# A change to a kernel

A Trainium2 kernel in raw Bass for eight cores. Each change is traced through the code before it is run; then its result is given, and at the end why.

## The inputs

The reference program's inputs, by name, type and shape, before any split over the cores:

~~~text
L0_attn_hidden_states: float32 [8, 2048, 2048]
L0_attn_Wq: float32 [2048, 2048]
L0_attn_Wk: float32 [2048, 2048]
L0_attn_Wv: float32 [2048, 2048]
L0_attn_Wb: float32 [2048, 2048]
L0_attn_Wo: float32 [2048, 2048]
L0_ffn_W_g: float32 [8192, 2048]
L0_ffn_W_u: float32 [8192, 2048]
L0_ffn_W_d: float32 [2048, 8192]
~~~

## The kernel

This version passes the check below. Parts that the changes do not touch are left out, as marked.

~~~python
import contextlib
import numpy as np
import concourse.bass as bass
import concourse.mybir as mybir
# ... lines 5 to 10 stand in the diff
AX = mybir.AxisListType
S = 2048
D = 2048
FH = 8192
NG = 4
NT = 4
# ... lines 17 to 34 stand in the diff
    def dram(name, shape, dt, kind="Internal"):
        return nc.dram_tensor(name, shape, dt, kind=kind).ap()
    x_h = dram("x", [S, D], F32, "ExternalInput")
    xt_h = dram("xt", [NT, 128, NDC * 512], F32, "ExternalInput")
    wa_h = dram("wa", [20, 128, NDC * 512], F32, "ExternalInput")
    wf_h = dram("wf", [NSTRIP, 128, 2048], F32, "ExternalInput")
    mask_h = dram("maskb", [128, 512], F32, "ExternalInput")
    ident_h = dram("ident", [128, 128], F32, "ExternalInput")
    y_h = dram("y", [S, D], F32, "ExternalOutput")
# ... lines 44 to 52 stand in the diff
            return nc.alloc_sbuf_tensor_at(name, [128, cols], dt, offset=offset)
        def sem(name):
            return stack.enter_context(nc.semaphore(name))
        wbuf = [at(f"w_{i}", 8192, BF16, A0 + i * 16384) for i in range(6)]
        xt = [at(f"xt_{i}", 8192, BF16, B0 + i * 16384) for i in range(2)]
        q_sb = [at(f"q_{i}", 2048, BF16, C0 + i * 4096) for i in range(2)]
        k_sb = [at(f"k_{i}", 2048, BF16, C0 + 8192 + i * 4096) for i in range(2)]
        u_sb = [at(f"u_{i}", 2048, BF16, C0 + 16384 + i * 4096) for i in range(2)]
        ost = at("ost", 2048, BF16, C0 + 24576)
# ... lines 62 to 86 stand in the diff
        banks = pb + pr
        s_const = sem("const_in")
# ... lines 89 to 93 left out
        s_ost = sem("o_out")
        s_ot = [sem(f"o_in{i}") for i in range(2)]
# ... lines 96 to 102 stand in the diff
        s_so = [sem(f"strip_out{i}") for i in range(2)]
        s_gu = [sem(f"gu_in{i}") for i in range(NRING)]
        s_wd = [sem(f"wd_in{i}") for i in range(4)]
        s_acc = [sem(f"acc_in{i}") for i in range(8)]
        s_y = [sem(f"y_out{i}") for i in range(8)]
        t_proj = sem("proj_mm")
        t_kt = sem("k_transposed")
        t_att = sem("att_mm")
        t_o = sem("o_mm")
# ... lines 112 to 118 stand in the diff
        v_kt = sem("k_tok_done")
        v_mask = sem("att_masked")
        v_o = sem("o_evac")
        v_st = sem("state_evac")
        v_wo = sem("wo_added")
        v_var = sem("ln1_var")
        v_nmr = sem("ln1_nmr")
        v_vr2 = sem("rms_var")
# ... lines 127 to 132 stand in the diff
        v_var2 = sem("ln2_var")
        v_nmr2 = sem("ln2_nmr")
# ... lines 135 to 137 left out
        a_sg = sem("strip_signed")
        a_sd = sem("ln1_sd")
        a_h = sem("h_done")
# ... lines 141 to 149 stand in the diff
            return s - s // 16 + 1
        def n_consumed(i):
# ... lines 152 to 159 stand in the diff
            def load_x(m):
                if m >= 2:
                    e.wait_ge(t_proj, 16 * (m - 1))
                    e.wait_ge(s_xsp[m % 2], 16)
                for c in range(4):
                    cs = slice(c * 2048, (c + 1) * 2048)
                    e.dma_start(xt[m % 2][:, cs], xt_h[m][:, cs]).then_inc(s_x[m % 2], 16)
            def load_w(i):
                if i >= 6:
                    e.wait_ge(t_proj, n_consumed(i - 6))
                for c in range(4):
# ... lines 171 to 176 stand in the diff
                if i == 0:
                    e.dma_start(mask[:, :], mask_h[:, :]).then_inc(s_const, 16)
                    e.dma_start(ident[:, :], ident_h[:, :]).then_inc(s_const, 16)
            load_x(1)
            load_w(4)
# ... lines 182 to 189 stand in the diff
                e.wait_ge(v_o, 4 * (m + 1))
                e.dma_start(so[t][:, g * 2048:(g + 1) * 2048], ost[:, :]).then_inc(s_ost, 16)
            def load_o(t):
                if t < 2:
                    e.wait_ge(t_proj, 16 * (NM - 1 + t))
                else:
                    e.wait_ge(t_wo, 16 * (t - 1))
                e.wait_ge(s_ost, 16 * (13 + t))
                e.dma_start(ot[t % 2][:, :], so[t]).then_inc(s_ot[t % 2], 16)
            def load_xin(b):
# ... lines 200 to 213 stand in the diff
                    e.dma_start(sis[ps * 1024:(ps + 1) * 1024].rearrange("(b p) -> p b", p=128),
                                iscol[:, ps * 8:(ps + 1) * 8]).then_inc(s_is, 16)
                e.wait_ge(s_is, 16 * (ps + 1))
                if ps:
                    e.wait_ge(v_g, 128)
# ... lines 219 to 249 stand in the diff
                    e.wait_ge(t_wo, 4 * NB)
                    e.wait_ge(s_h[b % 2], 16 * (b // 2 + 1))
# ... lines 252 to 259 stand in the diff
                    e.dma_start(sx[m], xt[m % 2][:, :]).then_inc(s_xsp[m % 2], 16)
                if 3 <= m < NM - 1:
                    t = (m + 1) % NT
                    e.wait_ge(t_proj, 16 * m)
                    e.wait_ge(s_xsp[t % 2], 16 * (t // 2 + 1))
# ... lines 265 to 270 stand in the diff
            load_o(1)
            for b in range(NB):
                if b == 2:
                    store_o(NM - 1)
# ... lines 275 to 277 left out
                if b + 2 < NB:
                    load_xin(b + 2)
                if b == 9:
                    share_is(0)
# ... lines 282 to 337 stand in the diff
                    for j in range(4):
                        bank = pr[j]
                        cs = slice(j * 512, (j + 1) * 512)
                        e.wait_ge(t_proj, n_proj(m, w, j))
                        if w == 0:
                            e.activation(q_sb[par][:, cs], bank[:, :], AF.Identity).then_inc(a_q, 1)
                        elif w == 1:
# ... lines 345 to 352 stand in the diff
            for b in range(NB):
# ... lines 354 to 357 left out
                e.activation(stats[:, c + 26:c + 27], stats[:, c + 25:c + 26], AF.Sqrt,
                             bias=stats[:, 88:89]).then_inc(a_sd, 1)
                e.wait_ge(v_nmr, b + 1)
                e.activation(xin[par][:, :], xin[par][:, :], AF.Identity,
                             bias=stats[:, c + 28:c + 29], scale=stats[:, c + 27:c + 28],
                             ).then_inc(a_h, 1)
# ... lines 364 to 373 stand in the diff
                e.wait_ge(a_z, b + 1)
                if b >= 2:
# ... lines 376 to 404 stand in the diff
                blk = g * 4 + w
                if j == 0:
                    if blk:
                        e.wait_ge(s_w[blk % 6], n_w(blk))
# ... lines 409 to 418 left out
                for dc in range(NDC):
                    if w < 2:
                        mm = e.matmul(pr[j][:, :],
# ... lines 422 to 424 left out
                    else:
                        mm = e.matmul(pr[j][:, :],
# ... lines 427 to 429 left out
                mm.then_inc(t_proj, 1)
# ... lines 431 to 478 left out
            def out_proj(b, dg):
# ... lines 480 to 487 left out
                for fc in range(NDC):
                    mm = e.matmul(pr[dg][:, :],
# ... lines 490 to 492 left out
                mm.then_inc(t_wo, 1)
            def transpose_xq(b):
                e.wait_ge(a_xq, b + 1)
                for half in range(2):
                    bank = pb[(b % 2) * 2 + half]
                    if b >= 2:
                        e.wait_ge(v_tr, 2 * (b - 2) + half + 1)
                    for d in range(8):
                        dc = half * 8 + d
                        mm = e.transpose(bank[:, :].bitcast(BF16)[:, d * 128:(d + 1) * 128],
                                         xqt[b % 2][:, dc * 128:(dc + 1) * 128], ident[:, :])
                    mm.then_inc(t_tr, 1)
# ... lines 505 to 513 left out
            for b in range(NB):
                for dg in range(4):
                    out_proj(b, dg)
                    if b < 2:
# ... lines 518 to 520 left out
                        else:
                            scan_b(NM - 1, i // 2)
                if b == 2:
                    e.wait_ge(v_o, 4 * NM)
# ... lines 525 to 580 stand in the diff
                e.wait_ge(t_kt, s + 1)
# ... lines 582 to 589 left out
                e.tensor_tensor(att[:, :], ps_att[:, :], mask[:, :], op=ALU.mult).then_inc(v_mask, 1)
            def scan_b(m, c):
                s = m * 4 + c
                e.wait_ge(t_o, s + 1)
                if c == 0 and m:
                    e.wait_ge(s_ost, 16 * m)
# ... lines 596 to 600 left out
            def mean_var(src, c, var_sem):
                e.drain()
                for i in range(4):
                    e.bn_stats(stats[:, c + i * 6:c + (i + 1) * 6], src[:, i * 512:(i + 1) * 512])
                e.drain()
                e.bn_aggr(stats[:, c + 24:c + 26], stats[:, c:c + 24]).then_inc(var_sem, 1)
            def scale_shift(c, nmr_sem):
                e.reciprocal(stats[:, c + 27:c + 28], stats[:, c + 26:c + 27])
                e.drain()
                e.tensor_scalar(stats[:, c + 28:c + 29], stats[:, c + 24:c + 25],
                                stats[:, c + 27:c + 28], -1.0,
                                op0=ALU.mult, op1=ALU.mult).then_inc(nmr_sem, 1)
            def ln1_add(b, dg):
                cs = slice(dg * 512, (dg + 1) * 512)
                x = xin[b % 2]
                e.wait_ge(t_wo, b * 4 + dg + 1)
                if dg == 0:
                    e.wait_ge(s_xin[b % 2], 16 * (b // 2 + 1))
                e.tensor_tensor(x[:, cs], x[:, cs], pr[dg][:, :], op=ALU.add).then_inc(v_wo, 1)
            def ln1_stats(b):
# ... lines 621 to 624 left out
                e.tensor_scalar(stats[:, c + 29:c + 30], stats[:, c + 25:c + 26],
                                stats[:, c + 27:c + 28], stats[:, c + 27:c + 28],
                                op0=ALU.mult, op1=ALU.mult).then_inc(v_vr2, 1)
            def ln1_scales(b):
# ... lines 629 to 632 left out
                e.drain()
                e.reciprocal(stats[:, c + 32:c + 33], stats[:, c + 31:c + 32])
                e.drain()
                e.tensor_scalar_mul(stats[:, c + 33:c + 34], stats[:, c + 32:c + 33],
                                    127.0).then_inc(v_sc, 1)
                e.wait_ge(a_sd2, b + 1)
                e.reciprocal(stats[:, c + 34:c + 35], stats[:, c + 30:c + 31])
                e.drain()
                e.tensor_scalar(iscol[:, b:b + 1], stats[:, c + 31:c + 32],
                                stats[:, c + 34:c + 35], 1.0 / 127.0,
                                op0=ALU.mult, op1=ALU.mult).then_inc(v_is, 1)
            def evac_xq(b):
                for half in range(2):
# ... lines 646 to 660 stand in the diff
            e.memset(stats[:, 91:92], -MAGIC).then_inc(v_set, 1)
            for m in range(NM):
                par = m % 2
                for i in range(16):
                    if i >= 12:
                        j = i - 12
                        cs = slice(j * 512, (j + 1) * 512)
                        e.wait_ge(t_proj, n_proj(m, 3, j))
                        e.wait_ge(a_b, m * 4 + j + 1)
                        e.tensor_tensor(u_sb[par][:, cs], u_sb[par][:, cs], pr[j][:, :],
                                        op=ALU.mult).then_inc(v_u, 1)
# ... lines 672 to 692 left out
            for b in range(2, NB):
                for dg in range(4):
                    ln1_add(b, dg)
# ... lines 696 to 739 stand in the diff
                sync_program(e)
# ... lines 741 to 753 left out
def _attention_weights(wq, wk, wb, wv, wo):
    out = np.empty((20, 128, NDC * 512), np.float32)
    for g in range(NG):
        for i, w in enumerate((wq, wk, wb, wv)):
            blk = w[:, g * 512:(g + 1) * 512]
            if i < 2:
                out[g * 4 + i] = blk.reshape(NDC, 128, 4, 128).transpose(1, 2, 0, 3).reshape(128, -1)
            else:
                out[g * 4 + i] = blk.reshape(NDC, 128, 512).transpose(1, 0, 2).reshape(128, -1)
    for dg in range(4):
        out[16 + dg] = wo[:, dg * 512:(dg + 1) * 512].reshape(NDC, 128, 512).transpose(
# ... lines 765 to 776 stand in the diff
    def host(a):
        return np.asarray(a, dtype=np.float32)
    x = host(L0_attn_hidden_states)
    shared = {
# ... lines 781 to 783 left out
        "maskb": np.ascontiguousarray(np.tile(np.triu(np.ones((128, 128), np.float32)), (1, 4))),
# ... lines 785 to 793 left out
~~~

## The check

Each version is built for the chip and then run in the instruction-level simulator with its race detector on. The run must end, and the outputs must be finite and agree with the reference within bounds. A version can fail by a data race, a semaphore race, a deadlock, NaN or inf, wrong values, a read of memory that it has not written, or a refusal by the build. The simulator fills memory that was never written with NaN and refuses most reads of bytes that still belong to an earlier tile. The race detector takes semaphore waits and drains, with what follows from them, as order. Queue order serves between TensorE's matmuls and transposes, except in the row-tile case below; on another engine it does not order a compute instruction's write after an earlier compute instruction's read, whatever the distance. It also counts as data races, when nothing orders them, two engines on one PSUM bank and 32-partition quadrant, reads included; two matmuls from different row tiles of one tiling mode into one bank and quadrant; and two Pool instructions in which different Q7 cores both read or both write the same 16 partitions, the cores being counted from each operand's start partition. A wait on an engine's compute instruction covers its earlier compute instructions. Most reads of SBUF or PSUM bytes last written under another tensor's name are refused, padding included.

## Change 1, to the kernel above

~~~diff
--- before.py
+++ after.py
@@ -5,6 +5,7 @@
 from concourse.bass_utils import run_bass_kernel_spmd
 F32 = mybir.dt.float32
 BF16 = mybir.dt.bfloat16
+F16 = mybir.dt.float16
 FP8 = mybir.dt.float8e4
 AF = mybir.ActivationFunctionType
 ALU = mybir.AluOpType
@@ -17,18 +18,20 @@
 NM = NG * NT
 NB = S // 128
 NDC = D // 128
-NQ = 4
+NE = 8
 NSTRIP = 192
-NRING = 8
+NUNIT = NSTRIP // 2
+NSA = 76
+NRING = 3
 LN_EPS = 1e-5
 RMS_EPS = 1e-8
 MAGIC = 12582912.0
 A0 = 4608
 B0 = A0 + 6 * 16384
 C0 = B0 + 2 * 16384
-D0 = C0 + 31 * 1024
+D0 = C0 + 36 * 1024
 E0 = D0 + 20 * 1024
-F0 = E0 + 7 * 1024
+F0 = E0 + 3 * 1024
 W_SLOT_OF_ACC = (4, 5, 0, 1)
 def build():
     nc = bass.Bass("TRN2", target_bir_lowering=False, dynamic_dma_scratch_size=4096)
@@ -44,9 +47,10 @@
     sx = dram("sx", [NT, 128, NDC * 512], BF16)
     so = dram("so", [NT, 128, NDC * 512], BF16)
     sh = dram("sh", [S, D], F32)
-    sxq = dram("sxq", [8, 128, NDC * 128], BF16)
+    sxq = dram("sxq", [4, 128, 8 * 512], F16)
     sis = dram("sis", [S], F32)
-    w8 = dram("w8", [NSTRIP, 128, 1024], BF16)
+    w8g = dram("w8g", [64, 128, 7 * 512], BF16)
+    w8d = dram("w8d", [32, 128, 4 * 512], BF16)
     stack = contextlib.ExitStack()
     with stack:
         def at(name, cols, dt, offset):
@@ -62,25 +66,35 @@
         ktok = at("ktok", 512, BF16, C0 + 28672)
         att = at("att", 512, BF16, C0 + 29696)
         st_sb = at("st", 512, BF16, C0 + 30720)
-        strip_f = [at(f"stripf_{i}", 2048, F32, D0 + i * 8192) for i in range(2)]
-        strip_8 = [at(f"strip8_{i}", 2048, FP8, D0 + 16384 + i * 2048) for i in range(2)]
+        strip_f = [at(f"stripf_{i}", 2048, F32, F0 + i * 8192) for i in range(2)]
+        s8 = [at(f"s8_{i}", 7168, FP8, F0 + 16384 + i * 7168) for i in range(2)]
         mask = at("mask", 512, BF16, E0)
         ident = at("ident_sb", 128, BF16, E0 + 1024)
         stats = at("stats", 96, F32, E0 + 1536)
         iscol = at("iscol", 16, F32, E0 + 2048)
-        isbc = at("isbc", 1024, F32, E0 + 3072)
+        isbc = at("isbc", 1024, F32, D0 + 16384)
         ot = [at(f"ot_{i}", 8192, BF16, B0 + i * 16384) for i in range(2)]
         xin = [at(f"xin_{i}", 2048, F32, F0 + i * 8192) for i in range(2)]
         zb = at("zb", 2048, F32, F0 + 16384)
         xqt = [at(f"xqt_{i}", 2048, BF16, F0 + 24576 + i * 4096) for i in range(2)]
-        xqs = [at(f"xqs_{i}", 2048, BF16, C0 + 16384 + i * 4096) for i in range(2)]
-        xq = at("xq", 16384, BF16, A0 + 2 * 16384)
+        xqs = [at(f"xqs_{i}", 2048, F16, C0 + 28672 + i * 4096) for i in range(2)]
+        xq = [[at(f"xq_{k}{n}", 4096, F16, A0 + (2 + k) * 16384 + n * 8192) for n in range(2)]
+              for k in range(2)]
+        sum_t1 = at("sum_t1", 4096, F16, D0)
+        sum_t2 = at("sum_t2", 4096, F16, D0 + 8192)
+        sum_t4 = at("sum_t4", 4096, F16, C0)
+        sum_t3 = xq[0][1]
         acc = [at(f"acc_{i}", 2048, F32, A0 + W_SLOT_OF_ACC[i // 2] * 16384 + (i % 2) * 8192)
                for i in range(8)]
-        p_sb = at("p", 16384, BF16, B0)
-        gu_w = [at(f"gu_{i}", 2048, FP8, C0 + i * 2048) for i in range(NRING)]
-        wd_w = [at("wd_0", 8192, FP8, C0 + 24576 - 8192)] + [
-            at(f"wd_{i}", 8192, FP8, F0 + (i - 1) * 8192) for i in range(1, 4)]
+        p_sb = at("p", 8192, BF16, B0)
+        wd_w = [at(f"wd_{i}", 4096, FP8, B0 + 16384 + i * 4096) for i in range(4)]
+        p1_sb = at("p1", 512, F32, C0 + 8192)
+        u2_sb = at("u2", 512, F32, C0 + 10240)
+        u3_sb = at("u3", 512, F32, C0 + 12288)
+        gu_w = [at(f"gu_{i}", 7168, FP8, C0 + 14336 + i * 7168) for i in range(NRING)]
+        products = ((0, xq[0][0], 0), (5, sum_t2, 1), (1, sum_t3, 2), (2, xq[1][0], 0),
+                    (4, sum_t1, 3), (3, sum_t4, 2), (6, xq[1][1], 3))
+        quad_out = ((0, 0), (1, 1), (1, 0), (0, 1))
         pb = [stack.enter_context(nc.psum_tensor(f"pb{i}", [128, 512], F32)) for i in range(4)]
         ps_att, ps_o, ps_st = pb[0], pb[1], pb[2]
         pr = [stack.enter_context(nc.psum_tensor(f"pr{i}", [128, 512], F32)) for i in range(4)]
@@ -96,7 +110,7 @@
         s_xin = [sem(f"xrow_in{i}") for i in range(2)]
         s_h = [sem(f"h_out{i}") for i in range(2)]
         s_xqs = [sem(f"xq_out{i}") for i in range(2)]
-        s_xqr = sem("xq_in")
+        s_xqr = [sem(f"xq_in{i}") for i in range(2)]
         s_is = sem("is_out")
         s_isb = sem("is_in")
         s_si = [sem(f"strip_in{i}") for i in range(2)]
@@ -112,7 +126,7 @@
         t_st = sem("state_mm")
         t_wo = sem("wo_mm")
         t_tr = sem("xq_transposed")
-        t_gu = sem("gu_mm")
+        t_gu = sem("gu_product")
         t_d = sem("down_mm")
         v_set = sem("consts_set")
         v_u = sem("u_done")
@@ -127,6 +141,10 @@
         v_sc = sem("quant_scale")
         v_is = sem("dequant_scale")
         v_tr = sem("xq_evac")
+        v_t = sem("xq_sums")
+        v_u2 = sem("u2_done")
+        v_u3 = sem("u3_done")
+        v_c22 = sem("c22_taken")
         v_g = sem("g_scaled")
         v_p = sem("p_done")
         v_acc = sem("acc_added")
@@ -141,9 +159,11 @@
         a_sd2 = sem("rms_sd")
         a_z = sem("z_done")
         a_xq = sem("xq_tok")
+        a_p1 = sem("p1_copied")
         a_silu = sem("silu_done")
         a_sd3 = sem("ln2_sd")
         a_y = sem("y_done")
+        g_s = [sem(f"signs_summed{i}") for i in range(4)]
         def n_proj(m, w, j):
             return (m * 4 + w) * 4 + j + 1
         def n_state(s):
@@ -152,8 +172,12 @@
             return n_proj((i // 4) * NT + NT - 1, i % 4, 3)
         def n_w(i):
             return 64 * (i // 6 + (1 if i % 6 else 0))
-        def ffn_bank(qq, fc, k):
-            return banks[(1 if qq == 0 and fc == 0 else fc % 2) * 4 + k]
+        def ffn_bank(is_u, k):
+            return banks[(0 if is_u else 4) + k]
+        def down_bank(tb, dg):
+            return banks[(0 if tb % 2 else 4) + dg]
+        def strips_due(m, i):
+            return min(NSA, ((m - 1) * 12 + i + 1) * NSA // 166)
         def wo_slot(dg):
             return (16 + dg) % 6
         def gpsimd_program(e):
@@ -171,6 +195,25 @@
                     cs = slice(c * 2048, (c + 1) * 2048)
                     e.dma_start(wbuf[i % 6][:, cs], wa_h[i][:, cs],
                                 ).then_inc(s_w[i % 6] if i else s_w0[c], 16)
+            def unit(n):
+                s = s8[n % 2]
+                ei, r = n // 12, n % 12
+                e.wait_ge(a_sg, 2 * n + 2)
+                if r >= 8:
+                    e.dma_start(w8d[ei * 4 + r - 8], s[:, 0:4096].bitcast(BF16),
+                                ).then_inc(s_so[n % 2], 16)
+                    return
+                a11, a21, a12, a22, s1, s2, s4 = (s[:, i * 1024:(i + 1) * 1024] for i in range(7))
+                done = ei * 8 + r + 1
+                e.tensor_tensor(s1, a21, a22, op=ALU.add, saturate=False).then_inc(g_s[0], 1)
+                e.wait_ge(g_s[0], done)
+                e.tensor_tensor(s2, s1, a11, op=ALU.subtract, saturate=False).then_inc(g_s[1], 1)
+                e.tensor_tensor(a21, a11, a21, op=ALU.subtract, saturate=False).then_inc(g_s[2], 1)
+                e.wait_ge(g_s[1], done)
+                e.tensor_tensor(s4, a12, s2, op=ALU.subtract, saturate=False).then_inc(g_s[3], 1)
+                e.wait_ge(g_s[2], done)
+                e.wait_ge(g_s[3], done)
+                e.dma_start(w8g[ei * 8 + r], s[:, :].bitcast(BF16)).then_inc(s_so[n % 2], 16)
             load_x(0)
             for i in range(4):
                 load_w(i)
@@ -182,8 +225,16 @@
             load_w(5)
             load_x(2)
             load_x(3)
-            for i in range(6, 20):
-                load_w(i)
+            units = 0
+            for m in range(1, NM):
+                for w in range(4):
+                    while units < strips_due(m, min(w * 4 + 3, 11)) // 2:
+                        unit(units)
+                        units += 1
+                    if m % 4 == 3 and m + 3 + w < 20:
+                        load_w(m + 3 + w)
+            for n in range(units, NUNIT):
+                unit(n)
         def sync_program(e):
             def store_o(m):
                 g, t = m // NT, m % NT
@@ -200,14 +251,19 @@
                 if b >= 2:
                     e.wait_ge(s_h[b % 2], 16 * (b // 2))
                     e.wait_ge(a_z, b - 1)
-                    e.wait_ge(v_sc, b - 1)
+                else:
+                    e.wait_ge(a_sg, NSA)
                 e.dma_start(xin[b % 2][:, :], x_h[b * 128:(b + 1) * 128, :]).then_inc(s_xin[b % 2], 16)
             def store_h(b):
                 e.wait_ge(a_h, b + 1)
                 e.dma_start(sh[b * 128:(b + 1) * 128, :], xin[b % 2][:, :]).then_inc(s_h[b % 2], 16)
             def store_xq(b):
                 e.wait_ge(v_tr, 2 * (b + 1))
-                e.dma_start(sxq[b - 8], xqs[b % 2][:, :]).then_inc(s_xqs[b % 2], 16)
+                cs = slice((b % 4) * 128, (b % 4 + 1) * 128)
+                for k in range(2):
+                    e.dma_start(sxq[k * 2 + b // 4 - 2].rearrange("p (d s) -> p d s", d=8)[:, :, cs],
+                                xqs[b % 2][:, k * 1024:(k + 1) * 1024].rearrange(
+                                    "p (d s) -> p d s", d=8)).then_inc(s_xqs[b % 2], 16)
             def share_is(ps):
                 e.wait_ge(v_is, 8 * (ps + 1))
                 with nc.allow_non_contiguous_dma(reason="1024 scales"):
@@ -219,31 +275,32 @@
                 e.dma_start(isbc[:, :], sis[ps * 1024:(ps + 1) * 1024].partition_broadcast(128),
                             ).then_inc(s_isb, 16)
             def load_gu(n):
-                q, i = (n // 32) % NQ, n % 32
-                strip = q * 48 + (i % 2) * 16 + i // 2
                 if n >= NRING:
-                    e.wait_ge(t_gu, 2 * (n - NRING + 1))
+                    e.wait_ge(t_gu, 7 * (n - NRING + 1))
+                elif n == NRING - 1:
+                    for i in range(2):
+                        e.wait_ge(s_xqs[i], 128)
                 else:
                     e.wait_ge(t_o, 4 * NM)
-                if n < 128:
-                    e.wait_ge(s_so[strip % 2], 16 * (strip // 2 + 1))
-                e.dma_start(gu_w[n % NRING][:, :].bitcast(BF16), w8[strip]).then_inc(s_gu[n % NRING], 16)
+                    e.wait_ge(s_ost, 16 * NM)
+                u = n // 8 * 12 + n % 8
+                if n < 64:
+                    e.wait_ge(s_so[u % 2], 16 * (u // 2 + 1))
+                e.dma_start(gu_w[n % NRING][:, :].bitcast(BF16), w8g[n % 64]).then_inc(s_gu[n % NRING], 16)
             def load_wd(qq):
                 for dg in range(4):
-                    strip = (qq % NQ) * 48 + 32 + dg * 4
                     if qq:
                         e.wait_ge(t_d, 32 * qq)
                     else:
-                        e.wait_ge(a_xq, NB)
-                        e.wait_ge(t_tr, 2 * NB)
-                        for i in range(2):
-                            e.wait_ge(s_xqs[i], 64)
-                    if qq < NQ:
-                        for i in range(2):
-                            e.wait_ge(s_so[i], 16 * (strip // 2 + 2))
-                    e.dma_start(wd_w[dg][:, :].bitcast(BF16).rearrange("p (s c) -> p s c", s=4),
-                                w8[strip:strip + 4].rearrange("s p c -> p s c"),
-                                ).then_inc(s_wd[dg], 16)
+                        e.wait_ge(t_wo, 4 * NB)
+                    if qq < NE:
+                        u = qq * 12 + 8 + dg
+                        e.wait_ge(s_so[u % 2], 16 * (u // 2 + 1))
+                    e.dma_start(wd_w[dg][:, :].bitcast(BF16), w8d[qq % NE * 4 + dg]).then_inc(s_wd[dg], 16)
+            def store_y(ps, tb):
+                e.wait_ge(a_y, ps * 8 + tb + 1)
+                row = (ps * 8 + tb) * 128
+                e.dma_start(y_h[row:row + 128, :], acc[tb][:, :]).then_inc(s_y[tb], 16)
             def load_acc(ps, tb):
                 b = ps * 8 + tb
                 if ps == 0:
@@ -252,8 +309,6 @@
                 else:
                     e.wait_ge(s_y[tb], 16)
                 e.dma_start(acc[tb][:, :], sh[b * 128:(b + 1) * 128, :]).then_inc(s_acc[tb], 16)
-            load_xin(0)
-            load_xin(1)
             for m in range(NM):
                 if m < NT:
                     e.wait_ge(s_x[m % 2], 64 * (m // 2 + 1))
@@ -265,6 +320,8 @@
                     e.wait_ge(s_xsp[(m + 1) % 2], 32)
                     e.dma_start(xt[(m + 1) % 2][:, :], sx[t]).then_inc(s_xr[(m + 1) % 2], 16)
                 if m == NM - 1:
+                    load_xin(0)
+                    load_xin(1)
                     load_o(0)
                 if m >= 1:
                     store_o(m - 1)
@@ -282,56 +339,67 @@
                 if b >= 11:
                     store_xq(b - 3)
                 if b == 10:
-                    for n in range(NRING):
-                        load_gu(n)
-            for tb in range(8):
-                load_acc(0, tb)
+                    load_gu(0)
+                    load_gu(1)
             for b in (13, 14, 15):
                 store_xq(b)
+            load_gu(2)
             for ps in range(2):
-                for q in range(NQ):
-                    qq = ps * NQ + q
-                    for i in range(32):
-                        if i >= NRING:
-                            load_gu(qq * 32 + i)
-                        if i == 15:
+                for q in range(NE):
+                    qq = ps * NE + q
+                    for i in range(8):
+                        n = qq * 8 + i + NRING
+                        if n < 128:
+                            load_gu(n)
+                        if i == 2:
                             load_wd(qq)
-                    if qq + 1 < 2 * NQ:
-                        for i in range(NRING):
-                            load_gu((qq + 1) * 32 + i)
-                    if q == NQ - 1:
-                        if ps == 0:
-                            e.wait_ge(t_gu, 256)
+                            if qq == 0:
+                                for tb in range(8):
+                                    load_acc(0, tb)
+                        if qq == NE and i >= 2:
+                            store_y(0, i - 2)
+                        if qq == NE and i >= 3:
+                            load_acc(1, i - 3)
+                    if qq == NE:
+                        store_y(0, 6)
+                        load_acc(1, 5)
+                        store_y(0, 7)
+                        load_acc(1, 6)
+                        load_acc(1, 7)
+                    if qq == NE - 1:
+                        e.wait_ge(t_gu, 7 * 64)
+                        for k in range(2):
                             for i in range(2):
-                                e.wait_ge(s_xqs[i], 64)
-                            for b in range(8):
-                                e.dma_start(
-                                    xq[:, :].rearrange("p (d s) -> p d s", d=NDC)[:, :, b * 128:(b + 1) * 128],
-                                    sxq[b].rearrange("p (d s) -> p d s", d=NDC)).then_inc(s_xqr, 16)
-                            share_is(1)
-                        for tb in range(8):
-                            e.wait_ge(a_y, ps * 8 + tb + 1)
-                            row = (ps * 8 + tb) * 128
-                            e.dma_start(y_h[row:row + 128, :], acc[tb][:, :]).then_inc(s_y[tb], 16)
-                        if ps == 0:
-                            for tb in range(8):
-                                load_acc(1, tb)
+                                e.dma_start(xq[i][k][:, :], sxq[i * 2 + k]).then_inc(s_xqr[i], 16)
+                        share_is(1)
+            for tb in range(8):
+                store_y(1, tb)
             for tb in range(8):
                 e.wait_ge(s_y[tb], 32)
         def scalar_program(e):
             def load_strip(i):
                 if i < NSTRIP:
                     e.dma_start(strip_f[i % 2][:, :], wf_h[i]).then_inc(s_si[i % 2], 16)
-            def sign_strips(first, n):
-                for i in range(first, min(first + n, NSTRIP)):
-                    e.wait_ge(s_si[i % 2], 16 * (i // 2 + 1))
-                    if i >= 2:
-                        e.wait_ge(s_so[i % 2], 16 * (i // 2))
-                    e.activation(strip_8[i % 2][:, :], strip_f[i % 2][:, :], AF.Sign,
-                                 saturate=False).then_inc(a_sg, 1)
+            def sign_strip(i):
+                n, half = i // 2, i % 2
+                s = s8[n % 2]
+                e.wait_ge(s_si[half], 16 * (n + 1))
+                if n >= 2:
+                    e.wait_ge(s_so[n % 2], 16 * (n // 2))
+                if i == NSA + 2:
+                    e.wait_ge(t_tr, 2 * NB)
+                if n % 12 < 8:
+                    out = s[:, 0:4096].rearrange("p (a c) -> p a c", a=2)[
+                        :, :, half * 1024:(half + 1) * 1024]
+                    src = strip_f[half][:, :].rearrange("p (a c) -> p a c", a=2)
+                else:
+                    out = s[:, half * 2048:(half + 1) * 2048]
+                    src = strip_f[half][:, :]
+                e.activation(out, src, AF.Sign, saturate=False).then_inc(a_sg, 1)
+                if i + 2 < NSTRIP and i + 2 != NSA and i + 2 != NSA + 1:
                     e.wait_ge(a_sg, i + 1)
-                    e.dma_start(w8[i], strip_8[i % 2][:, :].bitcast(BF16)).then_inc(s_so[i % 2], 16)
                     load_strip(i + 2)
+            strips = 0
             for m in range(NM):
                 par = m % 2
                 for w in range(3):
@@ -345,8 +413,10 @@
                             e.activation(k_sb[par][:, cs], bank[:, :], AF.Identity).then_inc(a_k, 1)
                         else:
                             e.activation(u_sb[par][:, cs], bank[:, :], AF.Sigmoid).then_inc(a_b, 1)
-                        if m and (w * 4 + j) % 2 == 1:
-                            sign_strips((m - 1) * 6 + (w * 4 + j) // 2, 1)
+                        if m:
+                            while strips < strips_due(m, w * 4 + j):
+                                sign_strip(strips)
+                                strips += 1
                 if m == 0:
                     load_strip(0)
                     load_strip(1)
@@ -364,10 +434,12 @@
                 e.wait_ge(v_vr2, b + 1)
                 e.activation(stats[:, c + 30:c + 31], stats[:, c + 29:c + 30], AF.Sqrt,
                              bias=stats[:, 89:90]).then_inc(a_sd2, 1)
-                sign_strips(90 + b, 1)
                 e.wait_ge(v_sc, b + 1)
                 if b:
                     e.wait_ge(a_xq, b)
+                else:
+                    for i in range(2):
+                        e.wait_ge(s_so[i], 16 * (NSA // 4))
                 e.activation(zb[:, :], xin[par][:, :], AF.Identity,
                              bias=stats[:, 90:91], scale=stats[:, c + 33:c + 34],
                              ).then_inc(a_z, 1)
@@ -376,29 +448,52 @@
                     e.wait_ge(t_tr, 2 * (b - 1))
                 e.activation(xqt[par][:, :], zb[:, :], AF.Identity,
                              bias=stats[:, 91:92]).then_inc(a_xq, 1)
-            for ps in range(2):
-                for q in range(NQ):
-                    qq = ps * NQ + q
-                    for fc in range(16):
-                        for th in range(2):
-                            n = (qq * 16 + fc) * 2 + th
-                            e.wait_ge(v_g, n + 1)
+            def ln2_sd(n):
+                c = 40 * (n % 2)
+                e.wait_ge(v_var2, n + 1)
+                e.activation(stats[:, c + 26:c + 27], stats[:, c + 25:c + 26],
+                             AF.Sqrt, bias=stats[:, 88:89]).then_inc(a_sd3, 1)
+            def ln2_y(n):
+                c = 40 * (n % 2)
+                e.wait_ge(v_nmr2, n + 1)
+                e.activation(acc[n % 8][:, :], acc[n % 8][:, :], AF.Identity,
+                             bias=stats[:, c + 28:c + 29],
+                             scale=stats[:, c + 27:c + 28]).then_inc(a_y, 1)
+            for i in range(2):
+                e.wait_ge(s_h[i], 16 * (NB // 2))
+                load_strip(NSA + i)
+            for qq in range(2 * NE):
+                for i in range(8):
+                    n, pair, is_u = qq * 8 + i, qq * 4 + i // 2, i % 2
+                    e.wait_ge(t_gu, 7 * n + 1)
+                    if n:
+                        e.wait_ge(v_u2, n)
+                    e.activation(p1_sb[:, :], ffn_bank(is_u, 0)[:, :], AF.Identity).then_inc(a_p1, 1)
+                    late = [t for t in range(8) if qq == NE and i and max(t - 1, 0) == i - 1]
+                    for tb in late:
+                        ln2_sd(tb)
+                    if not is_u:
+                        for k in range(4):
+                            fb, th = quad_out[k]
+                            fc = (i // 2) * 2 + fb
+                            e.wait_ge(v_g, pair * 4 + k + 1)
+                            if qq and i == 0 and k == 0:
+                                e.wait_ge(t_d, 32 * qq)
                             e.activation(p_sb[:, fc * 1024 + th * 512:fc * 1024 + (th + 1) * 512],
-                                         ffn_bank(qq, fc, th)[:, :],
-                                         AF.Silu).then_inc(a_silu, 1)
-                        if qq < 3:
-                            sign_strips(106 + (qq * 16 + fc) * 2, 2)
-                    if q == NQ - 1:
-                        for tb in range(8):
-                            n = ps * 8 + tb
-                            c = 40 * (tb % 2)
-                            e.wait_ge(v_var2, n + 1)
-                            e.activation(stats[:, c + 26:c + 27], stats[:, c + 25:c + 26],
-                                         AF.Sqrt, bias=stats[:, 88:89]).then_inc(a_sd3, 1)
-                            e.wait_ge(v_nmr2, n + 1)
-                            e.activation(acc[tb][:, :], acc[tb][:, :], AF.Identity,
-                                         bias=stats[:, c + 28:c + 29],
-                                         scale=stats[:, c + 27:c + 28]).then_inc(a_y, 1)
+                                         ffn_bank(0, k)[:, :], AF.Silu).then_inc(a_silu, 1)
+                            if k in (0, 2) and strips < NSTRIP:
+                                sign_strip(strips)
+                                strips += 1
+                    else:
+                        for k in range(2):
+                            if strips < NSTRIP:
+                                sign_strip(strips)
+                                strips += 1
+                    for tb in late:
+                        ln2_y(tb)
+            for tb in range(8):
+                ln2_sd(8 + tb)
+                ln2_y(8 + tb)
         def tensor_program(e):
             def proj(m, w, j):
                 g, par = m // NT, m % 2
@@ -525,56 +620,64 @@
                     e.wait_ge(v_st, n_state(4 * NM - 2))
                 if b >= 2:
                     transpose_xq(b - 2)
-            for ps in range(2):
-                for q in range(NQ):
-                    qq = ps * NQ + q
-                    for fc in range(16):
-                        for k in range(4):
-                            is_u, th = k // 2, k % 2
-                            bank = ffn_bank(qq, fc, k)
-                            blk = qq * 32 + fc * 2 + is_u
-                            if qq == 0 and fc < 2 and k == 2:
-                                transpose_xq(NB - 2 + fc)
-                            if th == 0:
-                                e.wait_ge(s_gu[blk % NRING], 16 * (blk // NRING + 1))
-                            if qq == 0 and fc == 0:
-                                e.wait_ge(v_wo, 4 * (NB - 1) + k + 1)
-                            elif qq == 0 and fc == 2:
-                                e.wait_ge(v_tr, 2 * NB)
-                            elif fc < 2 and qq:
-                                e.wait_ge(v_acc, (qq - 1) * 32 + (6 + fc) * 4 + k + 1)
-                            else:
-                                back = 1 if qq == 0 and fc == 1 else 2
-                                n = (qq * 16 + fc - back) * 2 + th + 1
-                                e.wait_ge(v_p if is_u else a_silu, n)
-                            if fc == 0 and ps == 1 and q == 0:
-                                e.wait_ge(s_xqr, 128)
-                            for dc in range(NDC):
-                                mm = e.matmul(bank[:, :],
-                                              gu_w[blk % NRING][:, dc * 128:(dc + 1) * 128],
-                                              xq[:, dc * 1024 + th * 512:dc * 1024 + (th + 1) * 512],
-                                              start=(dc == 0), stop=(dc == NDC - 1),
-                                              skip_group_check=True)
-                            mm.then_inc(t_gu, 1)
-                    for tb in range(8):
-                        for dg in range(4):
-                            bank = banks[(tb % 2) * 4 + dg]
-                            if tb == 0:
-                                e.wait_ge(s_wd[dg], 16 * (qq + 1))
-                                if dg == 0:
-                                    e.wait_ge(v_p, 32 * (qq + 1))
-                            if tb < 2:
-                                n = (qq * 16 + 14 + tb) * 2 + dg % 2 + 1
-                                e.wait_ge(v_p if dg >= 2 else a_silu, n)
-                            else:
-                                e.wait_ge(v_acc, qq * 32 + (tb - 2) * 4 + dg + 1)
-                            for kc in range(16):
-                                mm = e.matmul(bank[:, :],
-                                              p_sb[:, kc * 1024 + tb * 128:kc * 1024 + (tb + 1) * 128],
-                                              wd_w[dg][:, kc * 512:(kc + 1) * 512],
-                                              start=(kc == 0), stop=(kc == 15),
-                                              skip_group_check=True)
-                            mm.then_inc(t_d, 1)
+            def quad(qq, i):
+                n, pair, is_u = qq * 8 + i, qq * 4 + i // 2, i % 2
+                w = gu_w[n % NRING]
+                e.wait_ge(s_gu[n % NRING], 16 * (n // NRING + 1))
+                if i == 0 and qq % NE == 0:
+                    e.wait_ge(v_t, 4 * (qq // NE + 1))
+                for j, (a, x, k) in enumerate(products):
+                    if j in (0, 1, 2, 4):
+                        if n == 0:
+                            e.wait_ge(v_wo, 4 * (NB - 1) + k + 1)
+                        elif n == 1:
+                            e.wait_ge(v_tr, 2 * NB - 2 if k < 2 else 2 * NB + k - 3)
+                        elif i < 2:
+                            e.wait_ge(v_acc, (qq - 1) * 32 + (6 + is_u) * 4 + k + 1)
+                        else:
+                            e.wait_ge(v_p if is_u else a_silu, 4 * (pair - 1) + k + 1)
+                    elif j == 3:
+                        e.wait_ge(a_p1, n + 1)
+                    elif j == 5:
+                        e.wait_ge(v_u3, n + 1)
+                    else:
+                        e.wait_ge(v_c22, n + 1)
+                    for d in range(8):
+                        mm = e.matmul(ffn_bank(is_u, k)[:, :],
+                                      w[:, a * 1024 + d * 128:a * 1024 + (d + 1) * 128],
+                                      x[:, d * 512:(d + 1) * 512],
+                                      start=(d == 0 and j in (0, 1, 2, 4)), stop=(d == 7),
+                                      skip_group_check=True)
+                    mm.then_inc(t_gu, 1)
+                    if n == 0 and j == 3:
+                        transpose_xq(NB - 2)
+                    if n == 1 and j == 1:
+                        transpose_xq(NB - 1)
+            def down(qq, tb, dg):
+                last = qq * 4 + 3
+                if tb == 0:
+                    e.wait_ge(s_wd[dg], 16 * (qq + 1))
+                    e.wait_ge(a_silu, 4 * last + dg + 1)
+                elif tb == 1:
+                    e.wait_ge(v_p, 4 * last + dg + 1)
+                else:
+                    e.wait_ge(v_acc, qq * 32 + (tb - 2) * 4 + dg + 1)
+                if tb == 0 and dg == 0:
+                    e.wait_ge(v_p, 4 * last)
+                for kc in range(8):
+                    if tb == 0 and dg == 0 and kc == 6:
+                        e.wait_ge(v_p, 4 * last + 3)
+                    mm = e.matmul(down_bank(tb, dg)[:, :],
+                                  p_sb[:, kc * 1024 + tb * 128:kc * 1024 + (tb + 1) * 128],
+                                  wd_w[dg][:, kc * 512:(kc + 1) * 512],
+                                  start=(kc == 0), stop=(kc == 7), skip_group_check=True)
+                mm.then_inc(t_d, 1)
+            for qq in range(2 * NE):
+                for i in range(8):
+                    quad(qq, i)
+                for tb in range(8):
+                    for dg in range(4):
+                        down(qq, tb, dg)
         def vector_program(e):
             def scan_a(m, c):
                 s = m * 4 + c
@@ -646,15 +749,71 @@
                     bank = pb[(b % 2) * 2 + half]
                     src = bank[:, :].bitcast(BF16).rearrange("p (d s) -> p d s", d=8)
                     if b < 8:
-                        dst = xq[:, :].rearrange("p (d s) -> p d s", d=NDC)[
-                            :, half * 8:(half + 1) * 8, b * 128:(b + 1) * 128]
+                        dst = xq[half][b // 4][:, :].rearrange("p (d s) -> p d s", d=8)[
+                            :, :, (b % 4) * 128:(b % 4 + 1) * 128]
                     else:
                         dst = xqs[b % 2][:, half * 1024:(half + 1) * 1024].rearrange(
                             "p (d s) -> p d s", d=8)
                     e.wait_ge(t_tr, 2 * b + half + 1)
                     if b >= 10:
-                        e.wait_ge(s_xqs[b % 2], 16 * (b // 2 - 4))
+                        e.wait_ge(s_xqs[b % 2], 32 * (b // 2 - 4))
                     e.tensor_copy(dst, src).then_inc(v_tr, 1)
+            def xq_sum(i):
+                out, a, b = ((sum_t1, xq[0][1], xq[0][0]), (sum_t3, xq[1][1], xq[0][1]),
+                             (sum_t2, xq[1][1], sum_t1), (sum_t4, xq[1][0], sum_t2))[i]
+                e.drain()
+                e.tensor_tensor(out[:, :], a[:, :], b[:, :], op=ALU.subtract).then_inc(v_t, 1)
+            def quad_final(qq, i, k):
+                pair, is_u = qq * 4 + i // 2, i % 2
+                fb, th = quad_out[k]
+                fc = (i // 2) * 2 + fb
+                bank = ffn_bank(is_u, k)
+                if is_u:
+                    ts = slice(fc * 1024 + th * 512, fc * 1024 + (th + 1) * 512)
+                    e.wait_ge(a_silu, pair * 4 + k + 1)
+                    e.tensor_tensor(p_sb[:, ts], p_sb[:, ts], bank[:, :], op=ALU.mult).then_inc(v_p, 1)
+                else:
+                    if i == 0 and qq % NE == 0 and k == 0:
+                        e.wait_ge(s_isb, 16 * (qq // NE + 1))
+                    e.tensor_tensor(bank[:, :], bank[:, :], isbc[:, th * 512:(th + 1) * 512],
+                                    op=ALU.mult).then_inc(v_g, 1)
+            def ln2_stats(n):
+                mean_var(acc[n % 8], 40 * (n % 2), v_var2)
+            def ln2_scale(n):
+                e.wait_ge(a_sd3, n + 1)
+                scale_shift(40 * (n % 2), v_nmr2)
+            def quad(qq, i):
+                n, is_u = qq * 8 + i, i % 2
+                b0, b1, b2, b3 = (ffn_bank(is_u, k) for k in range(4))
+                e.wait_ge(t_gu, 7 * n + 2)
+                e.wait_ge(a_p1, n + 1)
+                e.tensor_tensor(u2_sb[:, :], b1[:, :], p1_sb[:, :], op=ALU.add).then_inc(v_u2, 1)
+                if n == 1:
+                    evac_xq(NB - 1)
+                e.wait_ge(t_gu, 7 * n + 3)
+                e.drain()
+                e.tensor_tensor(u3_sb[:, :], b2[:, :], u2_sb[:, :], op=ALU.add).then_inc(v_u3, 1)
+                if qq == NE and i:
+                    for tb in range(8):
+                        if max(tb - 1, 0) == i - 1:
+                            ln2_scale(tb)
+                e.wait_ge(t_gu, 7 * n + 4)
+                quad_final(qq, i, 0)
+                if n == 0:
+                    evac_xq(NB - 2)
+                e.wait_ge(t_gu, 7 * n + 5)
+                e.drain()
+                e.tensor_tensor(b1[:, :], b3[:, :], u3_sb[:, :], op=ALU.add).then_inc(v_c22, 1)
+                e.drain()
+                quad_final(qq, i, 1)
+                e.wait_ge(t_gu, 7 * n + 6)
+                e.tensor_tensor(b2[:, :], b2[:, :], u2_sb[:, :], op=ALU.add)
+                e.drain()
+                quad_final(qq, i, 2)
+                e.wait_ge(t_gu, 7 * n + 7)
+                e.tensor_tensor(b3[:, :], b3[:, :], u2_sb[:, :], op=ALU.add)
+                e.drain()
+                quad_final(qq, i, 3)
             e.memset(stats[:, 88:89], LN_EPS)
             e.memset(stats[:, 89:90], RMS_EPS)
             e.memset(stats[:, 90:91], MAGIC)
@@ -696,44 +855,35 @@
                 ln1_stats(b)
                 evac_xq(b - 2)
                 ln1_scales(b)
-            for ps in range(2):
-                for q in range(NQ):
-                    qq = ps * NQ + q
-                    for fc in range(16):
-                        if qq % NQ == 0 and fc == 0:
-                            e.wait_ge(s_isb, 16 * (ps + 1))
-                        for k in range(4):
-                            is_u, th = k // 2, k % 2
-                            bank = ffn_bank(qq, fc, k)
-                            if qq == 0 and fc < 2 and k == 3:
-                                evac_xq(NB - 2 + fc)
-                            n = (qq * 16 + fc) * 2 + th
-                            ts = slice(fc * 1024 + th * 512, fc * 1024 + (th + 1) * 512)
-                            e.wait_ge(t_gu, (qq * 16 + fc) * 4 + k + 1)
-                            if not is_u:
-                                e.tensor_tensor(bank[:, :], bank[:, :],
-                                                isbc[:, th * 512:(th + 1) * 512],
-                                                op=ALU.mult).then_inc(v_g, 1)
-                            else:
-                                e.wait_ge(a_silu, n + 1)
-                                e.tensor_tensor(p_sb[:, ts], p_sb[:, ts], bank[:, :],
-                                                op=ALU.mult).then_inc(v_p, 1)
-                    for tb in range(8):
-                        for dg in range(4):
-                            bank = banks[(tb % 2) * 4 + dg]
-                            cs = slice(dg * 512, (dg + 1) * 512)
-                            e.wait_ge(t_d, qq * 32 + tb * 4 + dg + 1)
-                            if q == 0 and dg == 0:
-                                e.wait_ge(s_acc[tb], 16 * (ps + 1))
-                            e.scalar_tensor_tensor(
-                                acc[tb][:, cs], bank[:, :], iscol[:, ps * 8 + tb:ps * 8 + tb + 1],
-                                acc[tb][:, cs], op0=ALU.mult, op1=ALU.add).then_inc(v_acc, 1)
-                        if q == NQ - 1:
-                            n = ps * 8 + tb
-                            c = 40 * (tb % 2)
-                            mean_var(acc[tb], c, v_var2)
-                            e.wait_ge(a_sd3, n + 1)
-                            scale_shift(c, v_nmr2)
+                if 10 <= b < 14:
+                    xq_sum(b - 10)
+            for qq in range(2 * NE):
+                ps, q = qq // NE, qq % NE
+                for i in range(8):
+                    quad(qq, i)
+                    if qq == NE:
+                        for tb in range(8):
+                            if max(tb - 1, 0) == i:
+                                ln2_stats(tb)
+                for tb in range(8):
+                    for dg in range(4):
+                        cs = slice(dg * 512, (dg + 1) * 512)
+                        e.wait_ge(t_d, qq * 32 + tb * 4 + dg + 1)
+                        if q == 0 and dg == 0:
+                            e.wait_ge(s_acc[tb], 16 * (ps + 1))
+                        e.scalar_tensor_tensor(
+                            acc[tb][:, cs], down_bank(tb, dg)[:, :],
+                            iscol[:, ps * 8 + tb:ps * 8 + tb + 1],
+                            acc[tb][:, cs], op0=ALU.mult, op1=ALU.add).then_inc(v_acc, 1)
+                    if qq == NE - 1 and 2 <= tb < 6:
+                        if tb in (2, 4):
+                            e.wait_ge(s_xqr[tb // 2 - 1], 32)
+                        if tb == 3:
+                            e.wait_ge(s_xqr[1], 32)
+                        xq_sum(tb - 2)
+                    if qq == 2 * NE - 1:
+                        ln2_stats(8 + tb)
+                        ln2_scale(8 + tb)
         with nc.Block() as block:
             @block.sync
             def _(e):
@@ -765,12 +915,13 @@
             1, 0, 2).reshape(128, -1)
     return out
 def _ffn_weights(wg, wu, wd):
-    out = np.empty((NQ, 48, 128, 2048), np.float32)
+    out = np.empty((NE, 24, 128, 2048), np.float32)
     for i, w in enumerate((wg, wu)):
-        out[:, i * 16:(i + 1) * 16] = w.reshape(NQ, 16, 128, NDC, 128).transpose(
-            0, 1, 4, 3, 2).reshape(NQ, 16, 128, 2048)
-    out[:, 32:] = wd.reshape(4, 512, NQ, 4, 4, 128).transpose(2, 0, 3, 5, 4, 1).reshape(
-        NQ, 16, 128, 2048)
+        blk = w.reshape(NE, 4, 2, 128, NDC, 128).transpose(0, 1, 2, 5, 4, 3)
+        for j in range(2):
+            out[:, 2 * i + j:16:4] = blk[:, :, j].reshape(NE, 4, 128, 2048)
+    out[:, 16:] = wd.reshape(4, 512, NE, 2, 4, 128).transpose(2, 0, 3, 5, 4, 1).reshape(
+        NE, 8, 128, 2048)
     return out.reshape(NSTRIP, 128, 2048)
 def kernel(L0_attn_hidden_states, L0_attn_Wq, L0_attn_Wk, L0_attn_Wv,
            L0_attn_Wb, L0_attn_Wo, L0_ffn_W_g, L0_ffn_W_u, L0_ffn_W_d):
~~~

### Trace

1. Hunks in diff order.
 - Constants: F16; NE, NUNIT, NSA=76, NRING=3; C0, D0, E0 and F0 spacing.
 - DRAM: sxq as [4,128,4096] F16; w8 split into w8g and w8d.
 - SBUF: strip_f and s8 at F0, isbc at D0+16384, xqs over ktok/att/st, xq as four tiles, sums, p1/u2/u3, three gu_w, four wd_w.
 - Semaphores: v_t, v_u2, v_u3, v_c22, a_p1, g_s, and s_xqr as a list.
 - Pool: `unit` forms sign sums; load_w is interleaved.
 - Sync: load_xin moved, its v_sc wait gone; store_xq, load_gu, load_wd, store_y and the reload rewritten; the load_acc calls moved.
 - Scalar: sign_strip pacing, p1 copy, late LN2.
 - Tensor: seven products per quad; `down`.
 - Vector: xq_sum, quad, finals.
 - Host: `_ffn_weights`.

2. Space. A0=4608, B0=102912, C0=135680, D0=172544, E0=193024, F0=196096. The top is xqt: 196096+32768=228864, under 229376 (224 KiB); the scratch is 4096 and A0 starts above that size. gu_w ends at C0+35840, xqs at C0+36864=D0, isbc at D0+20480=E0.

3. Algebra. Slots are a11,a21,a12,a22,s1,s2,s4, and slot 1 becomes a11-a21. sum_t4 = x10-t2 is the negative of Winograd's T4, so P4 is added. Bank 0: P1+P2. b1 = P5+u3, taken before P3 reaches bank 3: C22. b2 = P7-P4+u2: C21. b3 = P5+P3+u2: C12. `quad_out` gives (0,0),(1,1),(1,0),(0,1), which agrees. Sums reach 508 (exact in F16) and signs reach 4 (exact in FP8).

4. Host layout. `out[:, 2*i+j:16:4]` puts gate/up i, half j at strip 4t+2i+j, so unit 2t+i, half j. sign_strip writes column block a*2048+half*1024: half 0 gives a11,a12 and half 1 gives a21,a22. Down strip 16+2dg+h is unit 8+dg. Both match the readers.

5. Pool unit. Does s3 overwrite a21 before s1 has read it? The wait on g_s[0] at `done` precedes it. s4 waits for s2, and the DMA waits for g_s[2] and g_s[3]. Unit 0 waits for count 1, unit 12 (ei=1) for 9, unit 91 for 64. Reuse of s8: the sign waits `s_so[n % 2]` at 16*(n//2), and Pool inherits this through a_sg. All operands start at partition 0, so each core keeps its own partitions.

6. Attention phase. strips_due reaches 76 at m=14, i=9 (166*76//166). Could load_w block Pool while Scalar needs it? load_w(6) at m=3, w=0 needs t_proj 52; units due through that w come before it, so Scalar has the s_so it needs. load_w(18) at m=15 waits for block 12, consumed at m=15, w=0. No cycle.

7. F0 overlay. load_xin(0) waits `a_sg, NSA`, so strip_f has been read. zb's first write waits s_so at 16*19 on both; 38 units give 19 each. Losing the v_sc wait: a_z at b-1 is itself behind v_sc at b-1 on Scalar, so it still follows.

8. Return overlay. Strips 76/77 load after s_h=128 each and after Scalar's own a_z wait, so the xin reads are over. Does sign 76 write s8[0] over zb while the b=15 xqt activation still reads it? Queue order does not serve on Scalar. Sign 76 follows `e.wait_ge(v_g, 1)`; Vector gave that after `a_p1` 1, and the p1 copy is later on Scalar than that activation. A wait covers earlier ones, so it closes. s8[1] over xqt begins with strip 78, which waits t_tr 32.

9. C0 overlay. load_gu(0) and load_gu(1) wait t_o 64 and s_ost 256 (k, u, ost). gu_w[2] overlies xqs and waits s_xqs 128 each: four blocks, two DMAs, 16. xqs over ktok/att/st is first written at evac_xq(8), behind t_tr 17, after the scans on TensorE. sum_t4 over q_sb likewise. p1, u2 and u3 are behind t_gu.

10. Startup. n=0 uses pr behind v_wo 61..64. transpose_xq(14) follows j=3; Vector evacuates it after final 0, which needs t_gu 4: met. n=1 uses pb0/pb1 behind v_tr 30. transpose_xq(15) follows j=1, and Vector's evac follows u2, needing t_gu 9: met. Banks pb2/pb3 wait v_tr 31/32. load_gu(2) needs evac 15, which n=1 supplies without gu 2.

11. Quad orders. Accumulating P2 into bank 0 waits a_p1; P4 waits v_u3; P3 waits v_c22. Skill page PSUM, which says two engines on one bank and quadrant collide, reads included, is met: TensorE is in another bank while Vector or Scalar uses one. Each add has one PSUM input. u2 is rewritten next quad after the drain between the b3 add and final 3; u3 after the drain following c22; p1 after v_u2. Next use of gate bank k waits a_silu, of up bank k v_p.

12. Down. Even tb uses pr, odd pb. At qq=1, gate waits v_acc 25+k (tb 6) and up 29+k (tb 7). tb=0 reads th 0: kc 6 and 7 come from k 0 and 2, and `4 * last + 3` covers both. th 1 is complete at tb=1, dg=3. p_sb overwrite waits t_d 32*qq.

13. Supply. After step s, 39+s units are signed. n=63 needs unit 91 stored, so s at least 53; load_gu(63) waits t_gu 7*61. load_wd(7) needs unit 95, s=57. Scalar reaches these without that load, since gu runs three ahead and wd is needed only after step 63. 58 steps finish strip 191.

14. Pass change. The reload waits t_gu 448 and each s_xqr totals 32. xq_sum at tb=2 needs [0], at tb=3 [1]; both waits stand. The index k*2+b//4-2 in the store matches `sxq[i * 2 + k]`. share_is(1) waits v_g 128 = 32 pairs*4. Sums overwrite tiles after t_d, hence after the quads.

15. Late LN2. Stats 0,1 follow quad 64; sd and scale come in step 65. Stats 2 rewrite column 25 after a_sd3 1; scale 2 rewrites column 27 after a_sd3 3, which follows y 0 on Scalar. store_y waits a_y, load_acc waits s_y 16, and the adds of qq=8 wait s_acc 32. Sync at i=7 waits t_gu 504, which needs no acc load. No cycle.

16. Legality. FP8 by F16 matmul and FP8 adds on Pool are the new operand pairings; the Trainium skill does not forbid either in the printed text, and Pool touches no PSUM. That acceptance is the remaining uncertainty. The riskiest access is sign 76 over zb, closed by `e.wait_ge(v_g, pair * 4 + k + 1)` through a_p1. No fault was found, so the forecast is that the version passes.

Verdict before the run: it passes the check (chance of passing: 77 in 100).

### Result

The version deadlocked.

~~~text
DeadlockException: Deadlock detected!
simulate(): machine quiescent with 5 timeline(s) still parked — deadlock:
  Core 0: PE waits for ACT, ACT waits for PL, PL waits for PE.
  Core 0: PE is stuck at I-4038 (EventSemaphore, just before kernel.py:521): beta_done (Sem190) is 7 and must be >= 8. ACT I-959 (Activation, kernel.py:415) would add 1, but comes 5 instructions after I-954, where ACT is stuck; 56 more instructions would add to it.
  Core 0: ACT is stuck at I-954 (EventSemaphore, just before kernel.py:398): strip_out0 (Sem132) is 0 and must be >= 16. PL I-29607 (DMACopy, kernel.py:216) would add 16, but comes 15 instructions after I-29592, where PL is stuck; 47 more instructions would add to it.
  Core 0: PL is stuck at I-29592 (EventSemaphore, just before kernel.py:190): proj_mm (Sem157) is 31 and must be >= 32. PE I-4054 (Matmult, kernel.py:521) would add 1, but comes 16 instructions after I-4038, where PE is stuck; 224 more instructions would add to it.
  Core 0: SP is stuck at I-112 (EventSemaphore, just before kernel.py:242): o_evac (Sem170) is 3 and must be >= 4. DVE I-24019 (TensorCopy, kernel.py:699) would add 1, but comes 4 instructions after I-24015, where DVE is stuck; 60 more instructions would add to it.
  Core 0: DVE is stuck at I-24015 (EventSemaphore, just before kernel.py:829): proj_mm (Sem157) is 31 and must be >= 32. PE I-4054 (Matmult, kernel.py:521) would add 1, but comes 16 instructions after I-4038, where PE is stuck; 224 more instructions would add to it.
~~~

## Trying a fix

PE waits for beta_done 8, the sigmoid at m=1, w=2, j=3, with proj_mm at 31. Before it, ACT signs the strips due at index 10: `strips_due(1, 10)` is 11*76//166 = 5, so strip 4 is signed. It reuses `s8[0]` and waits for strip_out0 16, the DMA in `unit(0)`. PL has not reached that unit: it stands in `load_x(3)`, whose `e.wait_ge(t_proj, 16 * (m - 1))` asks for proj_mm 32. The change moved strip stores from ACT into Pool's `unit`, behind both startup loads, and the loop begins at `units = 0`. SP and DVE only follow. Unit 0 must be issued before `load_x(3)`, and may stay after `load_x(2)`, whose count of 16 needs no strip. The `load_w` calls in the loop already follow the units they need.

~~~diff
--- before.py
+++ after.py
@@ -225,6 +225,7 @@
             load_w(5)
             load_x(2)
+            unit(0)
             load_x(3)
-            units = 0
+            units = 1
             for m in range(1, NM):
                 for w in range(4):
~~~

`unit(0)` waits for a_sg 2, which Scalar reaches at m=1, index 4, with no store needed. Its DMA then frees strip 4, and only strips 0 to 4 are due before t_proj 32, so `load_x(3)` proceeds. Starting at `units = 1` keeps 96 units and every semaphore count; no space changes. The later `load_w` waits hold on recount. The remaining risk is a race or wrong value in the long FFN rewrite, which this early deadlock could have hidden. Chance of passing: 73 in 100.

The patched version passed the check.

The run confirms the ring and the order that breaks it; it was not a run on a chip. The patch cures the fault and keeps the whole change. It adds one order, `load_x(3)` behind `unit(0)`; the load's own wait on `t_proj` already needs that unit's store. Unit 1 may stay behind the load, since strip 6 is first due at m=2, i=3. No other place shows the slip.

## Why change 1 failed

The deciding rule comes from the code: each queue stops at its wait, so a store issued behind a wait cannot help to satisfy it. In the passing kernel Scalar signed each strip and issued its store itself, so no strip store stood behind Pool's wait on `t_proj`. A chip would hang too; the Trainium skill's page "Debugging Trainium Hangs" names unsatisfiable waits as a cause.

The trace in hindsight. Step 6 failed. It asked "Could load_w block Pool while Scalar needs it?", tested blocks 6 and 18, and closed with "No cycle." The unchanged `load_x(2)` and `load_x(3)` in front of the new `units` loop were not examined, though their waits now delay every unit.

Step 5 noted that reuse of `s8` waits on `s_so`, and step 6 computed where strip 75, the last of the attention phase, is due, at m=14, but no step ran `strips_due` for m=1. That formula run from i=0 to i=10, set beside the `16 * (m - 1)` of `load_x(3)`, would have shown the conflict. TensorE's wait on `a_b` is in left-out lines, but `pr[3]` is shared by w=2 and w=3 at j=3, so Scalar must empty it before the last product of the block.

Step 16's remaining doubt, the FP8 and F16 operands, was not the fault: the patched version keeps those operands and passes the check.

To carry over. When a change makes an engine's queue produce something another engine waits for, check every older wait already standing ahead of it on that queue, and run the first block by hand to see whether that wait needs the new product.
